# A change to a kernel

A Trainium2 kernel in raw Bass. Each change is traced through the code before it is run; then its result is given, and at the end why.

## The inputs

From the reference program:

~~~python
kernel_name = 'mk_decoder_postln_d1_seqx_r8_5469e0'
~~~

The reference program's inputs, by name, type and shape:

~~~text
x: float32 [16, 64, 512]
ctx_4096: float32 [16, 64, 512]
L0_attn_Wq: float32 [512, 512]
L0_attn_Wk: float32 [512, 128]
L0_attn_Wv: float32 [512, 128]
L0_attn_Wo: float32 [512, 512]
L0_xattn_Wq: float32 [512, 64]
L0_xattn_Wkv: float32 [1024, 64]
L0_xattn_Wout: float32 [64, 512]
L0_xattn_b_out: float32 [64]
L0_xattn_g: float32 [1, 64, 1]
L0_ffn_gate_w: float32 [16, 512]
L0_ffn_bias: float32 [16]
L0_ffn_Wg: float32 [16, 256, 512]
L0_ffn_Wu: float32 [16, 256, 512]
L0_ffn_Wd: float32 [16, 512, 256]
L0_ffn_Sg: float32 [256, 512]
L0_ffn_Su: float32 [256, 512]
L0_ffn_Sd: float32 [512, 256]
~~~

## The kernel

This version passes the check below. Parts that the changes do not touch are left out, as marked.

~~~python
from contextlib import ExitStack
import concourse.bass as bass
import concourse.mybir as mybir
import numpy as np
F32, F16, BF16, U32 = mybir.dt.float32, mybir.dt.float16, mybir.dt.bfloat16, mybir.dt.uint32
ALU = mybir.AluOpType
ACT = mybir.ActivationFunctionType
AX = mybir.AxisListType
B, S, H = 16, 64, 512
PAIRS = B // 2
HC = H // 128
NHQ, NHKV, D = 32, 8, 16
REP = NHQ // NHKV
NKV = NHKV * D
XH, XD = 8, 64
E, TOPK, I = 16, 4, 256
EPS = 1e-5
WS = 64.0
NEG = -1e30
LANES, SUBS = 96, 2
BLOCK = LANES * SUBS
BLOCKS = -(-((B * S * TOPK + E * (BLOCK - 1)) // BLOCK) // 2) * 2
TILES = SUBS * BLOCKS
LEAST = -(-B * S * TOPK // (2 * BLOCK))
SEL_STEP, ROWS_STEP, LANE_STEP, TABLES_STEP, PAIRS_STEP, ROW_Y_STEP, OWNER_STEP = 9, 19, 26, 28, 31, 36, 39
WEXP = 2 * I * HC + H * I // 128
ROUND = 1.5 * 2.0 ** 23
ZS = 16.0
def due(count):
    return not isinstance(count, int) or count > 0
def decoder_layer(nc, d):
    ctx = ExitStack()
    with ctx:
        def sb(name, shape, dt=F32):
            return ctx.enter_context(nc.sbuf_tensor(name, shape, dt))
        pairs_stack = ExitStack()
        def sb_pairs(name, shape, dt=F32):
            return pairs_stack.enter_context(nc.sbuf_tensor(name, shape, dt))
        def sem(name):
            return ctx.enter_context(nc.semaphore(name))
# ... lines 41 to 48 left out
        before = sb("before", [128, E, E])
# ... lines 50 to 129 left out
        x2_rows = nc.dram_tensor("x2_rows", (B * S, H), F32, kind="Internal").ap()
        y_rows = nc.dram_tensor("y_rows", (B * S * TOPK + TOPK, H), F32, kind="Internal").ap()
        pa = ctx.enter_context(nc.psum_tensor("pa", [128, 1536], F32))
        pf = ctx.enter_context(nc.psum_tensor("pf", [128, 512], F32))
        pk = ctx.enter_context(nc.psum_tensor("pk", [128, 1024], F32))
        px = ctx.enter_context(nc.psum_tensor("px", [128, 1024], F32))
        pgu = pk[:].rearrange("p (i c) -> p i c", i=2)
        py = px[:].rearrange("p (i c) -> p i c", i=2)
        GUP = [pgu[:, 0], pgu[:, 1], pgu[:, 0], py[:, 1]] + [pgu[:, 0], pgu[:, 1]] * 2
# ... lines 139 to 146 left out
        s_ln1, s_rs1 = sem("s_ln1"), sem("s_rs1")
        s_ch, s_cl, s_x1h, s_x1l = (sem(n) for n in ("s_ch", "s_cl", "s_x1h", "s_x1l"))
        s_kmm, s_kmax, s_kexp, s_ktr, s_kts = (sem(n) for n in ("s_kmm", "s_kmax", "s_kexp", "s_ktr", "s_kts"))
        s_kx, s_kxs, s_m, s_krec, s_mts = (sem(n) for n in ("s_kx", "s_kxs", "s_m", "s_krec", "s_mts"))
        s_qmm, s_qmax, s_qsub, s_qexp, s_qsum, s_qrec = (sem(n) for n in ("s_qmm", "s_qmax", "s_qsub", "s_qexp", "s_qsum", "s_qrec"))
        s_qnorm, s_qtr, s_xq = (sem(n) for n in ("s_qnorm", "s_qtr", "s_xq"))
        s_fin, s_oc, s_osq, s_var, s_vln, s_rst = (sem(n) for n in ("s_fin", "s_oc", "s_osq", "s_var", "s_vln", "s_rst"))
        s_ln2, s_rs2, s_x2st, s_x2t, s_xfh, s_xfl, s_gate, s_score = (
# ... lines 155 to 162 left out
        SETA, SETV, SETM, SETG = 3, 15, 10, 3
        LAST = [pa[:, 0:512], pa[:, 512:1024], pa[:, 1024:1536]]
        def ends(j):
            return isinstance(j, int) and j == PAIRS - 1
        def final_bank(j):
            return LAST[j - PAIRS + 2] if isinstance(j, int) and j >= PAIRS - 2 else pf
# ... lines 169 to 179 left out
        def follows(j):
            return not isinstance(j, int) or j >= 0
        def a_unit(j, u):
            return u if follows(j) else u + 1
        def x_unit(j):
            return 7 if follows(j) else 2
        def q_tile(j, u, lag):
            v = u - 2 - lag
            return (j, v) if v >= 0 else (j - 1, v + 8)
        def q_runs(j, u, lag, own, prev):
            return own if u - 2 - lag >= 0 else prev
        def k_tile(j, u):
            return (j + 1, u - 1) if u >= 1 else (j, 7)
        def k_runs(u, attend, own):
            return attend if u >= 1 else own
        CONSTS = [("ident", ident), ("rope", rope), ("kmask", kmask), ("mask_q", mask_q_in), ("mask_k", mask_k_in),
                  ("onesbd", onesbd), ("ones_gd", ones_gd), ("pick_g", pick_in), ("bias_t", bias_in)]
        RAW = [("wo", wo), ("xw", xw_in), ("wv", wv_in), ("wout", wout_in), ("xvec", xvec),
               ("gw", gw_in), ("gbias", gbias), ("before", before)]
        SHARED = [(1024 * c, 1024 * (c + 1)) for c in range(3)]
        BACK = pa[:].rearrange("p (h c) -> p h c", c=512)[:, 2::-2, :]
        with nc.Block() as block:
            @block.sync
            def _(sp):
                def load_xt(j):
                    if due(j):
                        sp.wait_ge(s_xl, j)
                    sp.dma_start(xt_st[:], d["xt"][bass.ds(j, 1)].rearrange("o p c t -> (o p) c t")).then_inc(s_ld_xt, 16)
                def load_x(j):
                    if due(4 * j - 3):
                        sp.wait_ge(s_ln1, 4 * j - 3)
                    sp.dma_start(x_st[:], d["x"][bass.ds(j, 1)].rearrange("o p h -> (o p) h")).then_inc(s_ld_x, 16)
                def load_c(j):
                    if due(2 * j):
                        sp.wait_ge(s_cl, 2 * j)
                    sp.dma_start(ctx_st[:], d["ctx"][bass.ds(j, 1)].rearrange("o p h -> (o p) h")).then_inc(s_ld_c, 16)
                def load_ct(j):
                    if due(j):
                        sp.wait_ge(s_kx, j)
                    sp.dma_start(ctxt_st[:], d["ctxt"][bass.ds(j, 1)].rearrange("o p c t -> (o p) c t")).then_inc(s_ld_ct, 16)
# ... lines 220 to 228 left out
                def store_x2(j):
                    sp.wait_ge(s_x2st, j + 1)
                    if due(16 * j):
                        sp.wait_ge(s_x2w, 16 * j)
                    sp.dma_start(x2_rows[bass.ds(128 * j, 128)], xres[:, bass.ds(j, 1), :].rearrange("p o h -> p (o h)")).then_inc(s_x2w, 16)
# ... lines 234 to 254 left out
            def _(pe):
# ... lines 256 to 291 left out
                def turn_shift(j):
                    pe.wait_ge(s_shift, 2 * j + 2)
                    for b in range(2):
                        for rp in range(2):
                            lo = 1024 + 256 * b + 128 * rp
                            mm = pe.matmul(pa[:, lo:lo + 128], shift[:, b, :, rp], identb[:], start=True, stop=True)
                    mm.then_inc(s_sht, 1)
# ... lines 299 to 322 left out
                def out_proj(j):
                    pe.wait_ge(s_ot, j + 1)
                    for r in range(REP):
                        mm = pe.matmul(pa[:, 1024:1536], o_t[:, r].rearrange("p b q -> p (b q)"), wo[:, r, :],
                                       start=(r == 0), stop=(r == REP - 1))
                    mm.then_inc(s_wo, 1)
                def setup():
                    pe.wait_ge(s_wraw, 16 * len(RAW))
                    for h in range(XH):
                        for b in range(2):
                            mm = pe.matmul(pf[64 * b:64 * b + 64, 64 * h:64 * h + 64], wv_in[:, h, :], wout_in[:, h, :],
                                           start=True, stop=True)
                    mm.then_inc(s_setp, 1)
                def start():
                    pe.wait_ge(s_wl, 2)
                    qkv(0)
                    setup()
                    pe.wait_ge(s_const, 16 * len(CONSTS))
                    pe.wait_ge(s_setv, SETM)
                    pe.wait_ge(s_seta, SETA)
                    pe.wait_ge(s_setg, SETG)
# ... lines 344 to 352 left out
                def k_turn(j, u):
                    pe.wait_ge(s_kexp, 8 * j + u + 1)
                    if due(8 * j + u):
                        pe.wait_ge(s_kts, 8 * j + u)
                    for t in range(4):
                        mm = pe.transpose(pk[:, 512 + 128 * t:640 + 128 * t], k_e[:, u % 2, 128 * t:128 * t + 128], ident[:])
                    mm.then_inc(s_ktr, 1)
# ... lines 360 to 382 left out
                def q_product(j, u, two):
                    b, nt = u // 4, u % 4
                    out = (pk if two and u % 2 else px)[:, 0:512]
                    if nt == 0:
                        pe.wait_ge(s_x1l, 2 * j + b + 1)
                    if two and (j, u) != (PAIRS - 2, 6):
                        pe.wait_ge(s_qsub, 8 * j + u - 1)
# ... lines 390 to 396 left out
                def q_turn(j, u):
                    pe.wait_ge(s_qnorm, 8 * j + u + 1)
                    if due(8 * j + u):
                        pe.wait_ge(s_xq, 8 * j + u)
                    for t in range(4):
                        mm = pe.transpose(px[:, 512 + 128 * t:640 + 128 * t], q_e[:, u % 2, 128 * t:128 * t + 128], ident[:])
                    mm.then_inc(s_qtr, 1)
# ... lines 404 to 433 left out
                def variance(j):
                    pe.wait_ge(s_osq, j + 1)
                    pe.matmul(pf[:], onesbd[:], osq[:], start=True, stop=True).then_inc(s_var, 1)
# ... lines 437 to 506 left out
            def _(act):
                def split_x(j):
                    act.wait_ge(s_ld_xt, 16 * (j + 1))
                    if due(j):
                        act.wait_ge(s_qkv, j)
                    act.activation(xt_h[:], xt_st[:], ACT.Copy).then_inc(s_xh, 1)
# ... lines 513 to 521 left out
                def q_out(j):
                    act.wait_ge(s_qkt, j + 1)
                    if due(2 * j):
                        act.wait_ge(s_sct, 2 * j)
                    act.activation(q_t[:].rearrange("p b r q -> p r b q"),
                                   pa[:, 1024:1536].rearrange("p (r b q) -> p r b q", r=REP, b=2), ACT.Copy).then_inc(s_qts, 1)
                def shift_out(j):
                    act.wait_ge(s_sht, j + 1)
                    act.activation(bias_t[64:128, :], pa[64:128, 1024:1536], ACT.Copy).then_inc(s_bias, 1)
                def a_exp(j, b):
                    act.wait_ge(s_sct, 2 * j + b + 1)
                    if due(2 * j - 1 + b):
                        act.wait_ge(s_pv, 2 * j - 1 + b)
                    act.activation(prob_t[:, b].rearrange("p g c -> p (g c)"), pa[:, 0:1024],
                                   ACT.Exp, scale=D ** -0.5).then_inc(s_aexp, 1)
                def a_total(j):
                    act.wait_ge(s_pv, 2 * j + 2)
                    if due(j):
                        act.wait_ge(s_ot, j)
                    act.activation(arec[:].rearrange("p (b c) -> p b c", b=2), BACK[:, :, 256:512], ACT.Ln).then_inc(s_aln, 1)
                    act.wait_ge(s_aln, j + 1)
                    act.activation(arec[:], arec[:], ACT.Exp, scale=-1.0).then_inc(s_arec, 1)
                def root1(j):
                    act.wait_ge(s_ln1, 4 * j + 3)
                    act.activation(ln1[:], mv1[:, 1:2], ACT.Ln, bias=eps[:]).then_inc(s_rs1, 1)
                    act.wait_ge(s_rs1, 2 * j + 1)
                    act.activation(rstd1[:], ln1[:], ACT.Exp, scale=-0.5).then_inc(s_rs1, 1)
                def split_c(j, b):
                    act.wait_ge(s_ld_c, 16 * (j + 1))
                    if due(8 * j - 4 + 4 * b):
                        act.wait_ge(s_kmm, 8 * j - 4 + 4 * b)
                    act.activation(cs[64 * b:64 * b + 64, b, :], ctx_st[64 * b:64 * b + 64, :], ACT.Copy).then_inc(s_ch, 1)
                def split_x1(j, b):
                    act.wait_ge(s_ln1, 4 * j + 4)
                    if due(8 * j - 4 + 4 * b):
                        act.wait_ge(s_qmm, 8 * j - 4 + 4 * b)
                    act.activation(xs[64 * b:64 * b + 64, b, :],
                                   xres[64 * b:64 * b + 64, bass.ds(j, 1), :].rearrange("p o h -> p (o h)"),
                                   ACT.Copy).then_inc(s_x1h, 1)
                def k_exp(j, u):
                    b, dt = u // 4, u % 4
                    act.wait_ge(s_kmax, 8 * j + u + 1)
                    if due(8 * j + u - 1):
                        act.wait_ge(s_ktr, 8 * j + u - 1)
                    if u == 0:
                        if due(j):
                            act.wait_ge(s_krec, j)
                    act.activation(k_e[:, u % 2, :], pk[:, 0:512], ACT.Exp, bias=kmx[:, u:u + 1], scale=-1.0,
                                   accum_out=ksum[:, dt, b:b + 1]).then_inc(s_kexp, 1)
                def k_out(j, u):
                    b, dt = u // 4, u % 4
                    act.wait_ge(s_ktr, 8 * j + u + 1)
                    if u == 0:
                        if due(j):
                            act.wait_ge(s_kx, j)
                    act.activation(k_t[:, b, :, 128 * dt:128 * dt + 128],
                                   pk[:, 512:1024].rearrange("p (t c) -> p t c", t=4), ACT.Copy).then_inc(s_kts, 1)
                def kx_out(j):
                    act.wait_ge(s_kx, j + 1)
                    if due(j):
                        act.wait_ge(s_m, j)
                    act.activation(kx[:], pf[:], ACT.Copy).then_inc(s_kxs, 1)
                def q_exp(j, u):
                    act.wait_ge(s_qsub, 8 * j + u + 1)
                    act.activation(q_e[:, u % 2, :], q_e[:, u % 2, :], ACT.Exp, scale=1 / WS).then_inc(s_qexp, 1)
                def q_tout(j, u):
                    b, nt = u // 4, u % 4
                    act.wait_ge(s_qtr, 8 * j + u + 1)
                    if u == 0:
                        if due(j):
                            act.wait_ge(s_fin, j)
                    act.activation(x_q[:, b, :, 128 * nt:128 * nt + 128],
                                   px[:, 512:1024].rearrange("p (t c) -> p t c", t=4), ACT.Copy).then_inc(s_xq, 1)
                def centre(j):
                    act.wait_ge(s_fin, j + 1)
                    if due(4 * j - 3):
                        act.wait_ge(s_ln2, 4 * j - 3)
                    act.activation(oc[:], final_bank(j)[:], ACT.Identity, bias=bc[:]).then_inc(s_oc, 1)
                    act.wait_ge(s_oc, j + 1)
                    act.activation(osq[:], oc[:], ACT.Square).then_inc(s_osq, 1)
                def root_o(j):
                    act.wait_ge(s_var, j + 1)
                    act.activation(ort[:], pf[:], ACT.Ln, bias=eps[:]).then_inc(s_vln, 1)
                    act.wait_ge(s_vln, j + 1)
                    act.activation(ort[:], ort[:], ACT.Exp, scale=-0.5).then_inc(s_rst, 1)
                def root2(j):
                    act.wait_ge(s_ln2, 4 * j + 3)
                    act.activation(ln2[:], mv2[:, 1:2], ACT.Ln, bias=eps[:]).then_inc(s_rs2, 1)
                    act.wait_ge(s_rs2, 2 * j + 1)
                    act.activation(rstd2[:], ln2[:], ACT.Exp, scale=-0.5).then_inc(s_rs2, 1)
                def x2t_hi(j):
                    act.wait_ge(s_x2t, j + 1)
                    act.activation(xf_h[:, bass.ds(j, 1)].rearrange("p o c t -> p (o c t)"), pf[:], ACT.Copy).then_inc(s_xfh, 1)
                def score_out(j):
                    act.wait_ge(s_gate, j + 1)
                    act.activation(score[:, bass.ds(j, 1), :].rearrange("p o e -> p (o e)"), pf[:, 0:E], ACT.Copy,
                                   scale=-1 / WS).then_inc(s_score, 1)
                def split_shared(c):
                    act.wait_ge(s_ldsh, 16)
                    for lo, hi in SHARED[c:c + 1]:
                        act.activation(sh_h[:, lo:hi], sh_raw[:, lo:hi], ACT.Copy, scale=WS).then_inc(s_shh, 1)
                def setup():
                    act.wait_ge(s_wraw, 16 * len(RAW))
                    act.activation(xwq_h[:], xw_in[:, 0, :], ACT.Copy, scale=WS).then_inc(s_seta, 1)
                    act.activation(xwk_h[:], xw_in[:, 1, :], ACT.Copy, scale=-1.0).then_inc(s_seta, 1)
                    act.activation(gw_h[:], gw_in[:], ACT.Copy, scale=WS).then_inc(s_seta, 1)
                def start():
                    split_x(0)
                    split_c(0, 0)
                    setup()
                    act.wait_ge(s_setv, SETM)
                def iteration(j, attend, own, prev, older):
                    for u in range(8):
                        qj, qu = q_tile(j, u, 0)
                        tj, tu = q_tile(j, u, 2)
                        au = a_unit(j, u)
                        if older and u == 0:
                            x2t_hi(j - 2)
                        if attend and au == 1:
                            values(j + 1)
                        if own and u == 1:
                            split_x1(j, 0)
                        if attend and au == 2:
                            q_out(j + 1)
                        if attend and au == 4:
                            if not follows(j):
                                act.wait_ge(s_setg, SETG)
                            shift_out(j + 1)
                        if q_runs(j, u, 2, own, prev):
                            q_tout(tj, tu)
                        if prev and not own and u in (2, 3):
                            split_shared(u - 1)
                        if k_runs(u, attend, own):
                            k_out(*k_tile(j, u))
                        if prev:
                            if u == 5:
                                root_o(j - 1)
                            if u == 6:
                                root2(j - 1)
                        if own and u == 0:
                            root1(j)
                        if attend:
                            k_exp(j + 1, u)
                        if attend and au == 6:
                            a_total(j + 1)
                        if q_runs(j, u, 0, own, prev):
                            q_exp(qj, qu)
                        if prev and not own and u == 1:
                            split_shared(0)
                        if attend == 2 and u == x_unit(j):
                            split_x(j + 2)
                        if older and u == 0:
                            score_out(j - 2)
                        if attend and u == 0:
                            split_c(j + 1, 1)
                        if own:
                            if u == 2:
                                split_x1(j, 1)
                            if u == 1:
                                kx_out(j)
                        if prev and u == 4:
                            if not due(j - 1):
                                act.wait_ge(s_setv, SETV)
                            centre(j - 1)
                        if attend:
                            if au in (4, 5):
                                a_exp(j + 1, au - 4)
                        if attend == 2 and u == 6:
                            split_c(j + 2, 0)
                act.preload_act_table_set("natural_log_exp_and_others")
                act.wait_ge(s_wqkv, 16)
                for c in range(0, HC, 2):
                    act.activation(wqkv_h[:, c:c + 2, :], w_in[:, c:c + 2, :], ACT.Copy, scale=WS).then_inc(s_wh, 1)
                walk(act, start, iteration)
            @block.vector
            def _(dve):
                def rotate(j):
                    dve.wait_ge(s_qkv, j + 1)
                    if due(j):
                        dve.wait_ge(s_qkt, j)
                    qk = pa[:, 0:H + NKV].rearrange("p (a b c) -> p a b c", b=2, c=8)
                    n = NHQ + NHKV
                    dve.tensor_tensor(qk_cos[:].rearrange("p a b c -> p a (b c)"), qk.rearrange("p a b c -> p a (b c)"),
                                      rope[:, 0, :].unsqueeze(1).to_broadcast([128, n, 16]), ALU.mult).then_inc(s_rope, 1)
                    for half in range(2):
                        dve.tensor_tensor(qk_sin[:, :, half, :], qk[:, :, 1 - half, :],
                                          rope[:, 1, 8 * half:8 * half + 8].unsqueeze(1).to_broadcast([128, n, 8]),
                                          ALU.mult).then_inc(s_rope, 1)
                    dve.wait_ge(s_rope, 4 * j + 3)
                    dve.tensor_tensor(qk_cos[:], qk_cos[:], qk_sin[:], ALU.add).then_inc(s_rope, 1)
                def key_blocks(j):
                    dve.wait_ge(s_qkt, j + 1)
                    if due(2 * j):
                        dve.wait_ge(s_sct, 2 * j)
                    dve.tensor_tensor(kbd[:],
                                      pa[:, 768:896].rearrange("p (b m) -> p b m", b=2).unsqueeze(2).to_broadcast([128, 2, 4, S]),
                                      kmask[:].unsqueeze(1).unsqueeze(3).to_broadcast([128, 2, 4, S]), ALU.mult).then_inc(s_kbd, 1)
                def a_max(j, b):
                    dve.wait_ge(s_sc, 2 * j + b + 1)
                    if b == 0:
                        if due(2 * j):
                            dve.wait_ge(s_shift, 2 * j)
                    dve.tensor_reduce(amax[:, b, :], pa[:, 0:1024].rearrange("p (g m) -> p g m", m=S), AX.X, ALU.max).then_inc(s_amax, 1)
                def a_shift(j):
                    hi = shift[:, :, 64:72, :].rearrange("p b c r -> p b (c r)")
                    lo = shift[:, :, 96:104, :].rearrange("p b c r -> p b (c r)")
                    dve.wait_ge(s_amax, 2 * j + 2)
                    if due(j):
                        dve.wait_ge(s_sht, j)
                    dve.tensor_scalar(hi, amax[:], -1.0, None, ALU.mult).then_inc(s_shift, 1)
                    dve.wait_ge(s_shift, 2 * j + 1)
                    dve.scalar_tensor_tensor(lo, amax[:], -1.0, hi, ALU.mult, ALU.subtract).then_inc(s_shift, 1)
                def o_norm(j):
                    dve.wait_ge(s_arec, j + 1)
                    if due(j):
                        dve.wait_ge(s_wo, j)
                    dve.tensor_tensor(o_t[:].rearrange("p r b q -> p b r q"),
                                      BACK[:, :, 0:256].rearrange("p b (r q) -> p b r q", r=REP),
                                      arec[:].rearrange("p (b r q) -> p b r q", r=REP, b=2), ALU.mult).then_inc(s_ot, 1)
                def norm1_stats(j):
                    dve.wait_ge(s_wo, j + 1)
                    dve.wait_ge(s_ld_x, 16 * (j + 1))
                    dve.tensor_tensor(y1[:], pa[:, 1024:1536], x_st[:], ALU.add).then_inc(s_ln1, 1)
                    dve.wait_ge(s_ln1, 4 * j + 1)
                    dve.bn_stats(st1[:], y1[:]).then_inc(s_ln1, 1)
                    dve.wait_ge(s_ln1, 4 * j + 2)
                    dve.memset(pause[:], 0.0)
                    dve.bn_aggr(mv1[:], st1[:]).then_inc(s_ln1, 1)
                def norm1(j):
                    dve.wait_ge(s_rs1, 2 * j + 2)
                    dve.tensor_scalar(xres[:, bass.ds(j, 1), :].rearrange("p o h -> p (o h)"), y1[:], mv1[:, 0:1], rstd1[:],
                                      ALU.subtract, ALU.mult).then_inc(s_ln1, 1)
                def k_max(j, u):
                    dve.wait_ge(s_kmm, 8 * j + u + 1)
                    if due(8 * j - 7 + u):
                        dve.wait_ge(s_kexp, 8 * j - 7 + u)
                    dve.tensor_reduce(kmx[:, u:u + 1], pk[:, 0:512], AX.X, ALU.min).then_inc(s_kmax, 1)
                def q_source(u, two):
                    return (pk if two and u % 2 else px)[:, 0:512].rearrange("p (h d) -> p h d", d=XD)
                def q_max(j, u, two):
                    dve.wait_ge(s_qmm, 8 * j + u + 1)
                    dve.tensor_reduce(qmx[:, u, :], q_source(u, two), AX.X, ALU.max).then_inc(s_qmax, 1)
                def q_less(j, u, two):
                    dve.wait_ge(s_qmax, 8 * j + u + 1)
                    if due(8 * j + u - 1):
                        dve.wait_ge(s_qtr, 8 * j + u - 1)
                    dve.tensor_tensor(q_e[:, u % 2, :].rearrange("p (h d) -> p h d", d=XD), q_source(u, two),
                                      qmx[:, u, :].unsqueeze(2).to_broadcast([128, XH, XD]), ALU.subtract).then_inc(s_qsub, 1)
                def q_total(j, u):
                    dve.wait_ge(s_qexp, 8 * j + u + 1)
                    dve.tensor_reduce(qsum[:, u, :], q_e[:, u % 2, :].rearrange("p (h d) -> p h d", d=XD), AX.X,
                                      ALU.add).then_inc(s_qsum, 1)
                    dve.wait_ge(s_qsum, 8 * j + u + 1)
                    if due(8 * j - 7 + u):
                        dve.wait_ge(s_qnorm, 8 * j - 7 + u)
                    dve.reciprocal(qrec[:, u, :], qsum[:, u, :]).then_inc(s_qrec, 1)
                def k_sums(j):
                    dve.wait_ge(s_kexp, 8 * j + 8)
                    if due(j):
                        dve.wait_ge(s_mts, j)
                    dve.reciprocal(krec[:], ksum[:]).then_inc(s_krec, 1)
                def m_out(j):
                    dve.wait_ge(s_m, j + 1)
                    dve.wait_ge(s_krec, j + 1)
                    if due(j) and not ends(j):
                        dve.wait_ge(s_fin, j)
                    to, of = (m_t7, LAST[2]) if ends(j) else (m_t, pf)
                    dve.scalar_tensor_tensor(to[:].rearrange("p t b o -> p (t b) o"),
                                             of[:].rearrange("p (g o) -> p g o", o=XD), XD ** -0.5,
                                             krec[:].rearrange("p t b -> p (t b)").unsqueeze(2).to_broadcast([128, 8, XD]),
                                             ALU.mult, ALU.mult).then_inc(s_mts, 1)
                def norm2_stats(j):
                    dve.wait_ge(s_rst, j + 1)
                    dve.scalar_tensor_tensor(y2[:], oc[:], xvec[:, 1:2], ort[:], ALU.mult, ALU.mult).then_inc(s_ln2, 1)
                    dve.wait_ge(s_ln2, 4 * j + 1)
                    dve.tensor_tensor(y2[:], y2[:], xres[:, bass.ds(j, 1), :].rearrange("p o h -> p (o h)"),
                                      ALU.add).then_inc(s_y2, 1)
                    dve.wait_ge(s_y2, j + 1)
                    dve.bn_stats(st2[:], y2[:]).then_inc(s_ln2, 1)
                    dve.wait_ge(s_ln2, 4 * j + 2)
                    dve.memset(pause[:], 0.0)
                    dve.bn_aggr(mv2[:], st2[:]).then_inc(s_ln2, 1)
                def norm2(j):
                    dve.wait_ge(s_rs2, 2 * j + 2)
                    if due(j):
                        dve.wait_ge(s_x2st, j)
                    dve.tensor_scalar(x2_st[:], y2[:], mv2[:, 0:1], rstd2[:], ALU.subtract, ALU.mult).then_inc(s_ln2, 1)
                def x2t_lo(j):
                    dve.wait_ge(s_xfh, j + 1)
                    dve.tensor_tensor(xf_l[:, bass.ds(j, 1)].rearrange("p o c t -> p (o c t)"), pf[:],
                                      xf_h[:, bass.ds(j, 1)].rearrange("p o c t -> p (o c t)"), ALU.subtract).then_inc(s_xfl, 1)
                def split_shared():
                    for c, (lo, hi) in enumerate(SHARED):
                        dve.wait_ge(s_shh, c + 1)
                        dve.scalar_tensor_tensor(sh_l[:, lo:hi], sh_raw[:, lo:hi], WS, sh_h[:, lo:hi],
                                                 ALU.mult, ALU.subtract).then_inc(s_shl, 1)
                def setup():
                    dve.wait_ge(s_const, 16 * len(CONSTS))
                    dve.tensor_copy(mask_q[:], mask_q_in).then_inc(s_setv, 1)
                    dve.tensor_copy(mask_k[:], mask_k_in).then_inc(s_setv, 1)
                    dve.wait_ge(s_wraw, 16 * len(RAW))
                    dve.tensor_reduce(bmean[:], xvec[:, 2:2 + XD], AX.X, ALU.add).then_inc(s_setv, 1)
                    dve.wait_ge(s_seta, SETA)
                    for raw, hi, lo in ((xw_in[:, 0, :], xwq_h[:], xwq_l[:]), (gw_in[:], gw_h[:], gw_l[:])):
                        dve.scalar_tensor_tensor(lo, raw, WS, hi, ALU.mult, ALU.subtract).then_inc(s_setv, 1)
                    dve.scalar_tensor_tensor(xwk_l[:], xw_in[:, 1, :], -1.0, xwk_h[:], ALU.mult, ALU.subtract).then_inc(s_setv, 1)
                def setup_values():
                    dve.wait_ge(s_setp, 1)
                    dve.tensor_reduce(pmean[:], pf[:].rearrange("p (h o) -> p h o", o=XD), AX.X, ALU.add).then_inc(s_setv, 1)
                    dve.scalar_tensor_tensor(bc[:], bmean[:], -1 / XD, xvec[:, 0:1], ALU.mult, ALU.add).then_inc(s_setv, 1)
                    dve.wait_ge(s_setv, 11)
                    dve.tensor_scalar(pmean[:], pmean[:], 1 / XD, None, ALU.mult).then_inc(s_setv, 1)
                    dve.wait_ge(s_setv, 13)
                    for b in range(2):
                        rows = slice(64 * b, 64 * b + 64)
                        dve.tensor_tensor(pbd[rows, :, b, :], pf[rows, :].rearrange("p (h o) -> p h o", o=XD),
                                          pmean[rows, :].unsqueeze(2).to_broadcast([64, XH, XD]), ALU.subtract).then_inc(s_setv, 1)
                def start():
                    setup()
                    rotate(0)
                    setup_values()
                    dve.wait_ge(s_setv, SETM)
                def iteration(j, attend, own, prev, older):
                    for u in range(8):
                        qj, qu = q_tile(j, u, 0)
                        tj, tu = q_tile(j, u, 1)
                        au = a_unit(j, u)
                        if older and u == 0:
                            x2t_lo(j - 2)
                        if attend and au == 7:
                            o_norm(j + 1)
                        if attend and q_runs(j, u, 1, own, prev):
                            q_total(tj, tu)
                        if own and u == 0:
                            k_sums(j)
                        if attend:
                            k_max(j + 1, u)
                        if q_runs(j, u, 0, own, prev):
                            q_max(qj, qu, not attend)
                        if not attend and q_runs(j, u, 1, own, prev):
                            q_total(tj, tu)
                        if q_runs(j, u, 0, own, prev):
                            q_less(qj, qu, not attend)
                        if own and u == (6 if attend else 3):
                            m_out(j)
                        if prev and u == 6:
                            norm2(j - 1)
                        if own and u == 0:
                            norm1(j)
                        if attend:
                            if u == 0 and follows(j):
                                rotate(j + 1)
                            if au == 1:
                                key_blocks(j + 1)
                            if au in (2, 3):
                                a_max(j + 1, au - 2)
                            if au == 3:
                                a_shift(j + 1)
                            if au == 7:
                                norm1_stats(j + 1)
                        if prev and not own and u == 3:
                            split_shared()
                        if prev and u == 5:
                            norm2_stats(j - 1)
                dve.memset(vbd[:], 0.0).then_inc(s_setv, 1)
                dve.memset(pbd[:], 0.0).then_inc(s_setv, 1)
                dve.memset(eps[:], EPS).then_inc(s_setv, 1)
                dve.memset(shift[:], 0.0).then_inc(s_setv, 1)
                for c in range(0, HC, 2):
                    dve.wait_ge(s_wh, c // 2 + 1)
                    dve.scalar_tensor_tensor(wqkv_l[:, c:c + 2, :], w_in[:, c:c + 2, :], WS, wqkv_h[:, c:c + 2, :],
                                             ALU.mult, ALU.subtract).then_inc(s_wl, 1)
                walk(dve, start, iteration)
            @block.gpsimd
            def _(pool):
                def setup():
                    pool.wait_ge(s_const, 16 * len(CONSTS))
                    pool.tensor_copy(identb[:], ident[:]).then_inc(s_setg, 1)
                    pool.tensor_copy(pick_g[:], pick_in).then_inc(s_setg, 1)
                    pool.tensor_copy(bias_t[0:64, :], bias_in[0:64, :]).then_inc(s_setg, 1)
                def q_norm(j, u):
                    pool.wait_ge(s_qrec, 8 * j + u + 1)
                    q = q_e[:, u % 2, :].rearrange("p (h d) -> p h d", d=XD)
                    pool.tensor_tensor(q, q, qrec[:, u, :].unsqueeze(2).to_broadcast([128, XH, XD]),
                                       ALU.mult).then_inc(s_qnorm, 1)
                def keep_x2(j):
                    pool.wait_ge(s_ln2, 4 * j + 4)
                    pool.wait_ge(s_x2t, j + 1)
                    pool.tensor_copy(xres[:, bass.ds(j, 1), :].rearrange("p o h -> p (o h)"), x2_st[:]).then_inc(s_x2st, 1)
                def split_x(j):
                    pool.wait_ge(s_ld_xt, 16 * (j + 1))
                    pool.wait_ge(s_xh, j + 1)
                    if due(j):
                        pool.wait_ge(s_qkv, j)
                    pool.tensor_tensor(xt_l[:], xt_st[:], xt_h[:], ALU.subtract).then_inc(s_xl, 1)
                def split_c(j, b):
                    pool.wait_ge(s_ch, 2 * j + b + 1)
                    if due(8 * j - 4 + 4 * b):
                        pool.wait_ge(s_kmm, 8 * j - 4 + 4 * b)
                    pool.tensor_tensor(cs[64 - 64 * b:128 - 64 * b, b, :], ctx_st[64 * b:64 * b + 64, :],
                                       cs[64 * b:64 * b + 64, b, :], ALU.subtract).then_inc(s_cl, 1)
                def split_x1(j, b):
                    pool.wait_ge(s_x1h, 2 * j + b + 1)
                    if due(8 * j - 4 + 4 * b):
                        pool.wait_ge(s_qmm, 8 * j - 4 + 4 * b)
                    pool.tensor_tensor(xs[64 - 64 * b:128 - 64 * b, b, :],
                                       xres[64 * b:64 * b + 64, bass.ds(j, 1), :].rearrange("p o h -> p (o h)"),
                                       xs[64 * b:64 * b + 64, b, :], ALU.subtract).then_inc(s_x1l, 1)
                def start():
                    split_x(0)
                    setup()
                    pool.wait_ge(s_setg, SETG)
                    split_c(0, 0)
                    pool.wait_ge(s_cl, 1)
                def iteration(j, attend, own, prev, older):
                    for u in range(8):
                        tj, tu = q_tile(j, u, 1)
                        if attend and u == 1:
                            pool.wait_ge(s_cl, 2 * j + 4)
                        if own and u in (2, 3):
                            pool.wait_ge(s_x1l, 2 * j + u - 1)
                        if attend == 2 and u == 7:
                            pool.wait_ge(s_cl, 2 * j + 5)
                        if q_runs(j, u, 1, own, prev):
                            q_norm(tj, tu)
                        if own or attend:
                            if u < 3:
                                if due(8 * j + u - 2):
                                    pool.wait_ge(s_qnorm, 8 * j + u - 2)
                        if attend and u == 0:
                            if follows(j):
                                pool.wait_ge(s_xl, j + 2)
                            split_c(j + 1, 1)
                        if own and u in (1, 2):
                            split_x1(j, u - 1)
                        if attend == 2:
                            if u == 6:
                                if due(8 * j + u - 2):
                                    pool.wait_ge(s_qnorm, 8 * j + u - 2)
                                else:
                                    pool.wait_ge(s_xl, j + 3)
                                split_c(j + 2, 0)
                            if u == x_unit(j):
                                split_x(j + 2)
                        if older and u == 4:
                            keep_x2(j - 2)
                walk(pool, start, iteration)
        pairs_stack.close()
        w_h = sb("w_h", [128, 2, WEXP], F16)
        w_l = sb("w_l", [128, 2, WEXP], F16)
        sg = sb("sg", [128, 2, I])
        z = sb("z", [128, 2, I])
        z_h = sb("z_h", [128, 2, 2, 128], F16)
        z_l = sb("z_l", [128, 2, 2, 128], F16)
        sig = sb("sig", [128, PAIRS, E])
        total = sb("total", [128, PAIRS])
        st3 = sb("st3", [128, PAIRS, 6])
        mv3 = sb("mv3", [128, PAIRS, 2])
        ln3 = sb("ln3", [128, PAIRS, 1])
        rstd3 = sb("rstd3", [128, PAIRS, 1])
        y3 = sb("y3", [128, 4, H])
        GUC = 2 * I * HC
        gu_raw = sb("gu_raw", [128, 2, GUC])
        dn_raw = sb("dn_raw", [128, 2, WEXP - GUC])
        tri = sb("tri", [128, 128], F16)
        count = sb("count", [128, 128])
        token = sb("token", [128, PAIRS])
        ones = sb("ones", [128, 128], F16)
        sel = sb("sel", [128, PAIRS, E], F16)
        mask = sb("mask", [128, PAIRS, TOPK, E])
        top = sb("top", [128, PAIRS, 8])
        top_e = sb("top_e", [128, PAIRS, 8], U32)
        top_f = sb("top_f", [128, PAIRS, 8])
        count_h = sb("count_h", [128, 128], F16)
        pick = sb("pick", [128, PAIRS, TOPK, E])
        blocks = sb("blocks", [128, E])
        begin = sb("begin", [128, E])
        end = sb("end", [128, E])
        by_pair = sb("by_pair", [128, BLOCKS // 2])
        pairs_f = sb("pairs_f", [128, 1])
        pairs_i = sb("pairs_i", [128, 1], mybir.dt.int32)
        wk = sb("wk", [128, PAIRS, TOPK])
        place = sb("place", [128, PAIRS, E])
        slot = sb("slot", [128, PAIRS, TOPK])
        tile_in = sb("tile_in", [128, PAIRS, TOPK])
        lane = sb("lane", [128, PAIRS, TOPK])
        row_y = sb("row_y", [128, TILES])
        at_lane = sb("at_lane", [128, PAIRS * TOPK, LANES], F16)
        at_tile = sb("at_tile", [128, PAIRS * TOPK, TILES], F16)
        at_token = sb("at_token", [128, PAIRS * TOPK, TILES], F16)
        neg = sb("neg", [128, PAIRS, 1])
        owner = sb("owner", [128, BLOCKS, E])
        earlier = sb("earlier", [128, E, E])
        row_f = sb("row_f", [128, BLOCKS])
        ids = sb("ids", [128, TILES], U32)
        ids_y = sb("ids_y", [128, TILES], U32)
        owner_i = sb("owner_i", [128, BLOCKS], mybir.dt.int32)
        first_e = sb("first_e", [128, 3, E])
        first_f = sb("first_f", [128, 3])
        first_i = sb("first_i", [128, 3], mybir.dt.int32)
        at_x = sb("at_x", [128, 4 * SUBS], U32)
        at_y = sb("at_y", [128, 2 * SUBS], U32)
        xg = sb("xg", [128, 2 * SUBS, H])
        xg_h = sb("xg_h", [128, 2, HC, BLOCK], F16)
        xg_l = sb("xg_l", [128, 2, HC, BLOCK], F16)
        ysb = sb("ysb", [128, 2 * SUBS, H])
        bg = sb("bg", [128, 2, BLOCK])
        bz = sb("bz", [128, 2, BLOCK])
        bz_h = sb("bz_h", [128, 2, 2, BLOCK], F16)
        bz_l = sb("bz_l", [128, 2, 2, BLOCK], F16)
        y_at = sb("y_at", [128, 3, TOPK * H])
        s_tab, s_sco, s_pos, s_ids = (sem(n) for n in ("s_tab", "s_sco", "s_pos", "s_ids"))
        h_gu, h_sg, h_z, h_zt, h_zh, h_zl, h_y = (sem(n) for n in ("h_gu", "h_sg", "h_z", "h_zt", "h_zh", "h_zl", "h_y"))
        s_xt, s_gxh, s_gxl, s_guh, s_gul, s_dnh, s_dnl, s_stage, s_yo, s_add = (
            sem(n) for n in ("s_xt", "s_gxh", "s_gxl", "s_guh", "s_gul", "s_dnh", "s_dnl", "s_stage", "s_yo", "s_add"))
        s_ldgu, s_lddn = ([sem(f"{n}{i}") for i in range(2)] for n in ("s_ldgu", "s_lddn"))
        s_ldx, s_sty = ([sem(f"{n}{i}") for i in range(2 * SUBS)] for n in ("s_ldx", "s_sty"))
        s_neg = sem("s_neg")
        s_stage_y, s_kth, s_diag, s_rows, s_sum = (sem(n) for n in ("s_stage_y", "s_kth", "s_diag", "s_rows", "s_sum"))
        s_max, s_put, s_put_act = (sem(n) for n in ("s_max", "s_put", "s_put_act"))
        s_passed, s_passed_sp = sem("s_passed"), sem("s_passed_sp")
        s_yg = [sem(f"s_yg{i}") for i in range(8)]
        EARLY, LATE = range(0, PAIRS // 2), range(PAIRS // 2, PAIRS)
        PIECES = [(0, GUC // 2), (GUC // 2, GUC)]
        XT = [pa[:, 0:512], pa[:, 512:1024]]
        XT0 = [pa[:, 0:512], pa[:, 1024:1536]]
        GU = [pk[:, 0:512], pk[:, 512:1024], px[:, 0:512], px[:, 512:1024]]
        gate_t = pk[:].rearrange("p (i c) -> p i c", i=2)[:, :, 0:BLOCK]
        up_t = px[:].rearrange("p (i c) -> p i c", i=2)[:, :, 0:BLOCK]
        YB = [pf[:], pa[:, 1024:1536]]
        YT = [gu_raw[:, 0], gu_raw[:, 1], dn_raw[:].rearrange("p s c -> p (s c)"), xg[:].rearrange("p q h -> p (q h)")]
        YT += [ysb[:].rearrange("p q h -> p (q h)")] + [y_at[:, i] for i in range(3)]
        ON_DVE = [TOPK, TOPK, 2] + [1] * 5
        ON_PE = [(t, k) for t in range(PAIRS) for k in range(ON_DVE[t], TOPK)]
        DVE_ROWS = [sum(ON_DVE[:t]) for t in range(PAIRS + 1)]
        DIAG = [m[:].rearrange("p i k e -> p (i k e)")[:, 128 * j:128 * j + 128] for m in (mask, pick) for j in range(4)]
        DIAG += [owner[:].rearrange("p b e -> p (b e)")[:, 128 * j:128 * j + 128] for j in range(4)]
        DIAG += [earlier[:].rearrange("p a e -> p (a e)")[:, 128 * j:128 * j + 128] for j in range(2)]
        DIAG += [m[:].rearrange("p i e -> p (i e)") for m in (place, sig)]
        DIAG += [m[:].rearrange("p c t -> p (c t)")[:, 128 * j:128 * j + 128] for m in (bg, bz) for j in range(3)]
        SUMS = [pk[:, 0:512], pk[:, 512:1024], pf[:], pa[:, 512:1024], px[:, 0:512], px[:, 512:1024], pa[:, 0:512], pa[:, 1024:1536]]
        KTH = [pk[0:LANES, TILES * k:TILES * k + TILES] for k in range(TOPK - 1)]
        def pairs_of_blocks(eng):
            return eng.value_load(pairs_i[0:1, 0:1], min_val=0, max_val=BLOCKS // 2 - LEAST) + LEAST
        with nc.Block() as block:
            @block.sync
            def _(sp):
                for name, tile in (("tri", tri), ("count", count), ("token", token)):
                    sp.dma_start(tile[:], d[name]).then_inc(s_tab, 16)
                sp.wait_ge(s_route, ROWS_STEP)
                def load_first(b):
                    e = sp.value_load(first_i[0:1, b:b + 1], min_val=0, max_val=E - 1)
                    sp.dma_start(gu_raw[:, b % 2], d["wgu"][bass.ds(e * 128, 128)]).then_inc(s_ldgu[b % 2], 16)
                    if b < 2:
                        sp.dma_start(dn_raw[:, b], d["wdn"][bass.ds(e * 128, 128)]).then_inc(s_lddn[b], 16)
                def load_gu(b, s):
                    e = sp.value_load(owner_i[0:1, bass.ds(b, 1)], min_val=0, max_val=E - 1)
                    sp.dma_start(gu_raw[:, s], d["wgu"][bass.ds(e * 128, 128)]).then_inc(s_ldgu[s], 16)
                def load_dn(b, s):
                    e = sp.value_load(owner_i[0:1, bass.ds(b, 1)], min_val=0, max_val=E - 1)
                    sp.dma_start(dn_raw[:, s], d["wdn"][bass.ds(e * 128, 128)]).then_inc(s_lddn[s], 16)
                def pair(p, behind):
                    last = behind == 1
                    for h in range(2):
                        if not (last or behind == 2 and h == 1):
                            sp.wait_ge(s_gul, 4 * p + 2 * h + 4)
                            sp.sem_inc(s_passed_sp, 1)
                            load_gu(2 * p + h + 3, 1 - h)
                        if not last:
                            sp.wait_ge(s_dnl, 2 * p + h + 1)
                            sp.sem_inc(s_passed_sp, 1)
                            load_dn(2 * p + h + 2, h)
                load_first(0)
                load_first(1)
                sp.wait_ge(s_gul, 2)
# ... lines 1097 to 1125 left out
                def sh_turn(i):
                    pe.wait_ge(h_z, i + 1)
                    if i >= 2:
                        pe.wait_ge(h_zl, i - 1)
                    for c in range(2):
                        mm = pe.transpose(pzt[i % 2][:, 128 * c:128 * c + 128], z[:, i % 2, 128 * c:128 * c + 128], ident[:])
                    mm.then_inc(h_zt, 1)
# ... lines 1133 to 1179 left out
                def turn_x(h, sub, to):
                    q = SUBS * h + sub
                    for c in range(HC):
                        mm = pe.transpose(to[q % 2][:, LANES * c:LANES * c + LANES], xg[0:LANES, q, 128 * c:128 * c + 128],
                                          ident[0:LANES, 0:LANES])
                    mm.then_inc(s_xt, 1)
# ... lines 1186 to 1265 left out
                def split_gu(s, piece):
                    lo, hi = PIECES[piece]
                    act.activation(w_h[:, s, lo:hi], gu_raw[:, s, lo:hi], ACT.Copy, scale=WS).then_inc(s_guh, 1)
                def sh_silu(i):
                    act.wait_ge(h_gu, i + 1)
                    if i >= 2:
                        act.wait_ge(h_z, i - 1)
                    act.activation(sg[:, i % 2, :], GUP[i][:, 0:I], ACT.Silu, scale=1 / WS).then_inc(h_sg, 1)
                def sh_split(i):
                    act.wait_ge(h_zt, i + 1)
                    if i >= 2:
                        act.wait_ge(h_y, i - 1)
                    act.activation(z_h[:, i % 2].rearrange("p c t -> p (c t)"), pzt[i % 2], ACT.Copy).then_inc(h_zh, 1)
# ... lines 1279 to 1291 left out
                def split_dn(s):
                    act.activation(w_h[:, s, GUC:WEXP], dn_raw[:, s], ACT.Copy, scale=WS).then_inc(s_dnh, 1)
                def split_x(h, sub, of):
                    act.activation(xg_h[:, h, :, LANES * sub:LANES * sub + LANES],
                                   of[(SUBS * h + sub) % 2][:, 0:HC * LANES].rearrange("p (c t) -> p c t", c=HC), ACT.Copy).then_inc(s_gxh, 1)
                def out(h, sub):
                    q = SUBS * h + sub
                    act.activation(ysb[0:LANES, q], YB[q % 2][0:LANES], ACT.Copy, scale=1 / (WS * ZS)).then_inc(s_yo, 1)
# ... lines 1300 to 1349 left out
                def roots3(t):
                    act.wait_ge(s_stat3, 2 * t + 2)
                    act.activation(ln3[:, t, :], mv3[:, t, 1:2], ACT.Ln, bias=eps[:]).then_inc(s_rs3, 1)
                    act.wait_ge(s_rs3, 2 * t + 1)
                    act.activation(rstd3[:, t, :], ln3[:, t, :], ACT.Exp, scale=-0.5).then_inc(s_rs3, 1)
                def norm3(t):
                    act.wait_ge(s_neg, t + 1)
                    if t >= 4:
                        act.wait_ge(s_out[t % 4], 16)
                    act.activation(y3[:, t % 4], xres[:, t, :], ACT.Identity, bias=neg[:, t], scale=rstd3[:, t, :]).then_inc(s_norm3, 1)
# ... lines 1360 to 1376 left out
                def step(ins):
                    nonlocal steps
                    ins.then_inc(s_route, 1)
                    steps += 1
                    dve.wait_ge(s_route, steps)
                choices = [128, PAIRS, TOPK, E]
                def sh_gate(i):
                    dve.wait_ge(h_sg, i + 1)
                    if i >= 2:
                        dve.wait_ge(h_zt, i - 1)
                    dve.scalar_tensor_tensor(z[:, i % 2, :], GUP[i][:, I:2 * I], ZS / WS, sg[:, i % 2, :],
                                             ALU.mult, ALU.mult).then_inc(h_z, 1)
                def sh_low(i):
                    dve.wait_ge(h_zh, i + 1)
                    dve.tensor_tensor(z_l[:, i % 2].rearrange("p c t -> p (c t)"), pzt[i % 2],
                                      z_h[:, i % 2].rearrange("p c t -> p (c t)"), ALU.subtract).then_inc(h_zl, 1)
                def sh_add(i):
                    dve.wait_ge(h_y, i + 1)
                    dve.scalar_tensor_tensor(xres[:, i, :], py[:, i % 2, :], 1 / (WS * ZS), xres[:, i, :],
                                             ALU.mult, ALU.add).then_inc(s_acc, 1)
                def shared(i, first, behind):
                    if i < behind:
                        sh_gate(i)
                    if first < i <= behind:
                        sh_low(i - 1)
                    if i >= first + 2:
                        sh_add(i - 2)
# ... lines 1404 to 1475 left out
                def split_gu(s, piece):
                    lo, hi = PIECES[piece]
                    dve.scalar_tensor_tensor(w_l[:, s, lo:hi], gu_raw[:, s, lo:hi], WS, w_h[:, s, lo:hi],
                                             ALU.mult, ALU.subtract).then_inc(s_gul, 1)
# ... lines 1480 to 1498 left out
                def split_x(h, sub, of):
                    hi = xg_h[:, h, :, LANES * sub:LANES * sub + LANES]
                    dve.tensor_tensor(xg_l[:, h, :, LANES * sub:LANES * sub + LANES],
                                      of[(SUBS * h + sub) % 2][:, 0:HC * LANES].rearrange("p (c t) -> p c t", c=HC),
                                      hi, ALU.subtract).then_inc(s_gxl, 1)
                def stage_x(h, b):
                    dve.tensor_copy(at_x[0:LANES, SUBS * h:SUBS * h + SUBS], ids[0:LANES, bass.ds(SUBS * b, SUBS)]).then_inc(s_stage, 1)
                def stage_y(h, b):
                    dve.tensor_copy(at_y[0:LANES, SUBS * h:SUBS * h + SUBS], ids_y[0:LANES, bass.ds(SUBS * b, SUBS)]).then_inc(s_stage_y, 1)
                def split_dn(p, h):
                    dve.wait_ge(s_dnh, 2 * p + h + 1)
                    dve.scalar_tensor_tensor(w_l[:, h, GUC:WEXP], dn_raw[:, h], WS, w_h[:, h, GUC:WEXP],
                                             ALU.mult, ALU.subtract).then_inc(s_dnl, 1)
# ... lines 1512 to 1567 left out
                def add_sums(t):
                    dve.wait_ge(s_rows, t - 1)
                    dve.wait_ge(s_add, DVE_ROWS[t + 1])
                    dve.scalar_tensor_tensor(xres[:, t, :], SUMS[t], 1 / (WS * ZS), xres[:, t, :], ALU.mult, ALU.add).then_inc(s_sum, 1)
# ... lines 1572 to 1579 left out
                def centre3(t):
                    dve.wait_ge(s_rs3, 2 * t + 2)
                    dve.tensor_scalar(neg[:, t], mv3[:, t, 0:1], rstd3[:, t, :], -1.0, ALU.mult, ALU.mult).then_inc(s_neg, 1)
# ... lines 1583 to 1612 left out
                def gather_x(q, column):
                    pool.sem_inc(s_passed, 1)
                    pool.indirect_dma_start(xg[0:LANES, q], None, x2_rows,
                                            bass.IndirectOffsetOnAxis(ap=at_x[0:LANES, column:column + 1], axis=0)).then_inc(s_ldx[q], 16)
                def put_y(b, h, sub):
                    q = SUBS * h + sub
                    pool.wait_ge(s_yo, SUBS * b + sub + 1)
                    pool.sem_inc(s_passed, 1)
                    pool.indirect_dma_start(y_rows, bass.IndirectOffsetOnAxis(ap=at_y[0:LANES, q:q + 1], axis=0),
                                            ysb[0:LANES, q], None, bounds_check=B * S * TOPK + TOPK - 1, oob_is_err=False).then_inc(s_sty[q], 16)
# ... lines 1623 to 1653 left out
def layouts(i):
# ... lines 1655 to 1669 left out
    mask_q = np.tile(np.eye(S, dtype=np.float32), (1, 2))
# ... lines 1671 to 1683 left out
    return {
# ... lines 1685 to 1699 left out
        "kmask": c(np.tile(np.repeat(np.eye(4, dtype=np.float32), D, 0), (2, 1))),
# ... lines 1701 to 1705 left out
def kernel(**inputs):
# ... lines 1707 to 1710 left out
    d = {n[:-5]: nc.dram_tensor(n, a.shape, mybir.dt.from_np(a.dtype), kind="ExternalInput").ap() for n, a in arrays.items()}
    d["out"] = nc.dram_tensor("out_dram", (PAIRS, 128, H), F32, kind="ExternalOutput").ap()
# ... lines 1713 to 1716 left out
~~~

## The check

Each version is built for the chip and then run in the instruction-level simulator with its race detector on. The run must end, and the outputs must be finite and agree with the reference within bounds. A version can fail by a data race, a semaphore race, a deadlock, NaN or inf, wrong values, a read of memory that it has not written, or a refusal by the build. The simulator fills memory that was never written with NaN and refuses most reads of bytes that still belong to an earlier tile. The race detector takes semaphore waits and drains, with what follows from them, as order. Queue order serves between TensorE's matmuls and transposes, except in the row-tile case below; on another engine it does not order a compute instruction's write after an earlier compute instruction's read, whatever the distance. It also counts as data races, when nothing orders them, two engines on one PSUM bank and 32-partition quadrant, reads included; two matmuls from different row tiles of one tiling mode into one bank and quadrant; and two Pool instructions in which different Q7 cores both read or both write the same 16 partitions, the cores being counted from each operand's start partition. A wait on an engine's compute instruction covers its earlier compute instructions. Most reads of SBUF or PSUM bytes last written under another tensor's name are refused, padding included.

## Change 1, to the kernel above

~~~diff
--- before.py
+++ after.py
@@ -675,7 +675,7 @@
                         if attend and u == 0:
                             split_c(j + 1, 1)
                         if own:
-                            if u == 2:
+                            if u == 3:
                                 split_x1(j, 1)
                             if u == 1:
                                 kx_out(j)
@@ -938,8 +938,8 @@
                         tj, tu = q_tile(j, u, 1)
                         if attend and u == 1:
                             pool.wait_ge(s_cl, 2 * j + 4)
-                        if own and u in (2, 3):
-                            pool.wait_ge(s_x1l, 2 * j + u - 1)
+                        if own and u in (2, 4):
+                            pool.wait_ge(s_x1l, 2 * j + u // 2)
                         if attend == 2 and u == 7:
                             pool.wait_ge(s_cl, 2 * j + 5)
                         if q_runs(j, u, 1, own, prev):
@@ -952,8 +952,10 @@
                             if follows(j):
                                 pool.wait_ge(s_xl, j + 2)
                             split_c(j + 1, 1)
-                        if own and u in (1, 2):
-                            split_x1(j, u - 1)
+                        if own and u in (1, 3):
+                            if u == 3:
+                                pool.wait_ge(s_qnorm, 8 * j + 1)
+                            split_x1(j, u // 2)
                         if attend == 2:
                             if u == 6:
                                 if due(8 * j + u - 2):
~~~

### Trace

1. The hunks.
 - ACT `iteration`: `split_x1(j, 1)` moves from u = 2 to u = 3. It touches `xs[64:128, 1]`, `xres` and `s_x1h`.
 - Pool head of a step: the `s_x1l` waits move from u in (2, 3) to u in (2, 4), with value `2 * j + u // 2`.
 - Pool body: the second `split_x1` moves from u = 2 to u = 3 behind a new wait, `s_qnorm` at `8 * j + 1`. Its index becomes `u // 2`.

2. Arithmetic. The old waits were 2j+1 at u = 2 and 2j+2 at u = 3. The new ones are 2j+2//2 = 2j+1 at u = 2 and 2j+4//2 = 2j+2 at u = 4. The calls are `split_x1(j, 0)` at u = 1 and `split_x1(j, 1)` at u = 3. For j = 0 this gives waits 1 and 2; for j = 3, 7 and 8; for j = 7, 15 and 16. Each split adds one to `s_x1l`, so every target is issued earlier on the same queue.

3. Does the split at u = 3 overlap a `q_norm` on other Q7 cores? `split_x1(j, 1)` writes `xs[0:64, 1, :]` from operands at partitions 64 to 127, so core 0 reads partitions that core 4 reads in `q_norm`. The Trainium skill's GPSIMD page says program order does not hold the cores together; a semaphore wait is needed. At u = 3, `q_tile(j, 3, 1)` gives v = 0, tile (j, 0), and `q_runs` returns `own`, true here. That `q_norm` raises `s_qnorm` to 8j+1. The added `pool.wait_ge(s_qnorm, 8 * j + 1)` is exactly this count and comes after the call. It covers all earlier Pool instructions.

4. What follows the split? Later in u = 3 there is no Pool compute: `split_c(j + 2, 0)` belongs to u = 6, `split_x` to u = 7 (`x_unit` when j >= 0), and `keep_x2` to u = 4. At u = 4 the wait for 2j+2 stands ahead of `q_norm(j, 1)` and of `keep_x2`. So nothing overlaps on that side.

5. What lost its protection? At u = 3, `q_norm(j, 0)` formerly followed the wait for 2j+2. Now only split 0 can precede it, and the wait for 2j+1 at u = 2 has finished that one; split 1 is issued after it. The retained `if u < 3` wait at u = 2 asks `s_qnorm` for 8j, met by tile (j-1, 7) run just before; at j = 0 `due(0)` skips it. Split 0 against split 1 is ordered by the same 2j+1.

6. Is there a cycle through PE? `q_product(j, 4)` waits `s_x1l` at 2j+2. That now needs `q_norm(j, 0)`, hence `q_total(j, 0)` on DVE at u = 3, `q_exp(j, 0)` on ACT at u = 2, and `q_less(j, 0)`, whose `s_qtr` target 8j-1 is of pair j-1. `q_product(j, 0)` of pair j's query products feeds this, and its own wait is 2j+1, from split 0.

7. Can ACT reach its split? Ahead of it at u = 3 are `q_tout` of (j-1, 7), `k_out(j+1, 2)`, `k_exp(j+1, 3)` and `q_exp(j, 1)`. They need `q_product(j, 1)` and key products up to unit 3. Tile (j, 4) is consumed by `q_max` at u = 6. PE's `iteration` is left out, so its exact lead is not seen; a blockage would need PE to issue tile (j, 4) ahead of unit 3's key work, and no printed line suggests it. In the last pair `attend` is false, the key calls vanish, and `two` has its second bank. DVE there runs `q_total(j, 0)` at u = 3 after `q_max(j, 1)`, which needs just tile (j, 1).

8. Do the data hazards hold? ACT's split waits `s_ln1` at 4j+4 (from `norm1`, u = 0) and `s_qmm` at 8j, so the previous pair's reads of `xs[:, 1]` are over. Pool waits `s_x1h` at 2j+2, then raises `s_x1l`, on which PE waits, so both halves are written before tile (j, 4) reads them. `keep_x2(j)`, the overwrite of `xres` pair j, comes two iterations later, behind the u = 4 wait for 2j+2, which also covers ACT's read through `s_x1h`.

9. Counters: `s_x1h`, `s_x1l` and `s_qnorm` still have one incrementing engine each in unchanged order, so no wait can be met by another increment. Operands and sizes are unaltered.

10. Weighing: the riskiest new access is Pool's split at u = 3 beside `q_norm(j, 0)` and `q_norm(j, 1)`. It is closed before by the `s_qnorm` wait at 8j+1 and after by the `s_x1l` wait at u = 4. PE's unseen order leaves a small doubt of a deadlock. The forecast is that the version passes.

Verdict before the run: it passes the check (chance of passing: 92 in 100).

### Result

The version passed the check.

## Why change 1 passed

A near version failed with a data race:

~~~text
RaceCondition: Serialization hazard (Pool instruction with Q7 core 4 reading SBUF partitions 64-79 then Pool instruction with Q7 core 0 reading SBUF partitions 64-79): the earlier instruction is Pool instruction #16 and engine Pool is only synchronized with Pool instructions through #15 when the current instruction issues; two Q7 cores both reading, or both writing, the same 16 SBUF partitions at the same time can corrupt data and hang the Pool engine (seen on trn2 hardware). Make the Pool engine wait for the earlier instruction's completion before it issues the current one.
Earlier instruction:
[cut]
~~~

From that version to this one:

~~~diff
--- before.py
+++ after.py
@@ -954,4 +954,6 @@
                             split_c(j + 1, 1)
                         if own and u in (1, 3):
+                            if u == 3:
+                                pool.wait_ge(s_qnorm, 8 * j + 1)
                             split_x1(j, u // 2)
                         if attend == 2:
~~~

The most fragile place is Pool at u = 3. There `q_norm(j, 0)` runs in place on `q_e[:, 0, :]` over 128 partitions, so core 4 reads partitions 64-79. Next on the queue comes `split_x1(j, 1)`, whose `xres` operand (`64 * b:64 * b + 64` with b = 1) starts at partition 64, so core 0 reads partitions 64-79. The GPSIMD page states that consecutive Pool instructions are no barrier between Q7 cores and asks for a wait on the producer's semaphore; that two readers also count comes from the check's rules and the message.

`pool.wait_ge(s_qnorm, 8 * j + 1)` is that wait: `q_norm(j, 0)` raises `s_qnorm` to exactly 8j+1. On the other side, `pool.wait_ge(s_x1l, 2 * j + u // 2)` at u = 4 asks for 2j+2 before `q_norm(j, 1)`.

The near version differs only by the wait at u = 3. Its message names core 4 reading and then core 0 reading partitions 64-79, with Pool synchronized only through #15 and the earlier instruction being #16, directly after. The operands are cut, but the one wait that differs stands between `q_norm(j, 0)` and `split_x1(j, 1)`, so these are the pair; that j is 0 is likely. The retained `if u < 3` wait does not reach u = 3.

The trace in hindsight. Step 3 decided it: it matched 8j+1 to the `q_norm` just issued, and step 4 closed the far side. Step 6's chain checks: `q_less(j, 0)` waits `s_qtr` at 8j-1, raised by pair j-1. Step 7 rested partly on the left-out PE `iteration` and was marked so; the pass settles its doubt of a deadlock in the simulator, on a chip not run.

To carry over. When a Pool instruction whose operand starts at partition 64 moves behind another Pool instruction over the same partitions, check for a wait on that neighbour's completion before it and on its own completion before the next such instruction.
